# A change to a kernel

A Trainium2 kernel in Tile. Each change is traced through the code before it is run; then its result is given, and at the end why.

## The inputs

The reference program's inputs, by name, type and shape:

~~~text
x: float32 [4, 192, 128, 128]
L0_conv_w_qkv: float32 [768, 192, 1, 1]
L0_conv_w_dw: float32 [768, 1, 3, 3]
L0_conv_w_proj: float32 [192, 192, 1, 1]
L0_conv_w_fc1: float32 [12, 192, 1, 1]
L0_conv_b_fc1: float32 [12]
L0_conv_w_fc2: float32 [192, 12, 1, 1]
L0_conv_b_fc2: float32 [192]
L0_conv_temperature: float32 [8, 1, 1]
L1_conv_pos_w: float32 [192, 1, 3, 3]
L1_conv_pos_b: float32 [192]
L1_conv_qkv_w: float32 [576, 192]
L1_conv_proj_w: float32 [192, 192]
~~~

## The kernel

This version passes the check below. Parts that the changes do not touch are left out, as marked.

~~~python
from contextlib import ExitStack
import concourse.bass as bass
import concourse.tile as tile
from concourse import mybir
from concourse._compat import with_exitstack
F32 = mybir.dt.float32
BF16 = mybir.dt.bfloat16
AF = mybir.ActivationFunctionType
ALU = mybir.AluOpType
AX = mybir.AxisListType
B, C, H, W = 4, 192, 128, 128
HEADS0 = 8
# ... lines 13 to 15 left out
HALF = 96
G = 64
NG = 3
RB = 4
NB = H // RB
PX = RB * W
RING = 12
RING_V = 16
SPARE = 3
NT = 9
HD1 = 32
ROW = NG * 4 * NT
PARTED = (slice(0, 60), slice(64, 112))
QR = 28
STRIP = 32
ENGINES = "PE DVE POOL ACT SP DMA".split()
class Schedule:
    LATENCY = 0.2
    def __init__(self, change, change_rank):
        self.ops, self.pools = [], {}
        self.change, self.change_rank = change, change_rank
    def add(self, engine, rank, cost, run, after=(), shape=None, latency=LATENCY):
        op = dict(engine=engine, rank=rank, cost=cost, run=run, shape=shape, latency=latency, seq=len(self.ops))
        op.update(after=list(after), first=[], users=[], issued=[])
        self.ops.append(op)
        return op
    def hold(self, pool, bufs, first, last):
        self.pools.setdefault((pool, bufs), []).append((first, last))
    def order(self):
        import heapq
        for (_, bufs), held in self.pools.items():
            held.sort(key=lambda h: (h[0]["rank"], h[0]["seq"]))
            for i, (first, _) in enumerate(held):
                if i >= bufs:
                    first["after"] += held[i - bufs][1]
                if i and held[i - 1][0] is not first:
                    first["first"].append(held[i - 1][0])
        for op in self.ops:
            op["left"] = len(op["after"]) + len(op["first"])
            for o in op["after"]:
# ... lines 56 to 69 left out
        while events:
# ... lines 71 to 75 left out
            for engine, ops in ready.items():
# ... lines 77 to 88 left out
                for o in op["users"]:
                    release(o, end + op["latency"] * (o["engine"] != engine))
# ... lines 91 to 93 left out
def runs(n, dy, size, reflect):
    p, i = divmod(n, NB)
    out = []
    for o in range(RB):
        r = i * RB + o + dy
        if not 0 <= r < H:
            if not reflect:
                continue
            r = -r if r < 0 else 2 * (H - 1) - r
        at = (p * H + r) % size
        if out and out[-1][2] + out[-1][1] == o:
            nxt = out[-1][0] + out[-1][1]
            if nxt % size == at and nxt < size + SPARE:
                out[-1][1] += 1
                continue
        out.append([at, 1, o])
    return out
def reached(n, dy):
    p, i = divmod(n, NB)
    rows = [i * RB + o + dy for o in range(RB)]
    return {p * NB + (-r if r < 0 else 2 * (H - 1) - r if r >= H else r) // RB for r in rows if -4 < r < H + 3}
# ... lines 115 to 117 left out
    def tile(self, shape, dtype, tag, name):
        at = self.given * self.width % self.whole.shape[1]
        self.given += 1
        return self.whole[:, at : at + self.width]
SINGLE = tuple(tuple((r, 1) for r in range(4)) for _ in range(4))
PAIRED = (((0, 2), (2, 2)), ((0, 2), (2, 1), (3, 1)), ((0, 2), (2, 2)), ((0, 1), (1, 2), (3, 1)))
class Rows:
# ... lines 125 to 135 left out
        first, j = self.place(t)
# ... lines 137 to 146 left out
    def spread_taps(self, t, copy):
        band, few = self.bands[t % 3], self.few[t]
        for i in range(4):
            group = slice(i * STRIP, (i + 1) * STRIP)
            copy(band[group, :, :, :, 1 : STRIP - 1], few[:, :, :, :, 1 : STRIP - 1])
            for e, m in ((i, 0), ((i + 1) % 4, STRIP - 1)):
                copy(band[group, e, :, :, m : m + 1], few[:, e, :, :, m : m + 1])
    def first_taps(self):
        for t in range(3):
            self.load_taps(t)
        for t, copy in enumerate((self.nc.vector.tensor_copy, self.nc.scalar.copy, self.nc.gpsimd.tensor_copy)):
            self.spread_taps(t, copy)
    def load_rows(self, t, pieces):
        first, j = self.place(t)
# ... lines 161 to 165 left out
        for e, r, n in pieces:
            c0 = first + j + e * (CH0 // 4)
            to = (r + e) % 4 * STRIP
            self.nc.sync.dma_start(
                self.u[t][to : to + n * STRIP, e].rearrange("p c w -> p (c w)"),
# ... lines 171 to 181 left out
class Stage:
    def __init__(self, ctx, tc, prefix, sbuf, psum, pools={}, change=(0.13, 0.05)):
        self.nc, self.bufs = tc.nc, {**sbuf, **psum}
        self.schedule, self.tiles, self.written, self.readers = Schedule(*change), {}, {}, {}
        self.pools = dict(pools)
        for n, k in self.bufs.items():
            if n in pools:
                continue
            space = dict(space=bass.MemoryType.PSUM) if n in psum else {}
            self.pools[n] = ctx.enter_context(tc.tile_pool(name=prefix + n, bufs=k, **space))
    def hold(self, tag, first, *last):
        self.schedule.hold(tag, self.bufs[tag], first, list(last))
    def tile(self, tag, key, shape=(128, PX), dtype=F32):
        t = self.tiles[key] = self.pools[tag].tile(list(shape), dtype, tag=tag, name="_".join(map(str, key)))
        return t
    def fill(self, kind, m, n, size, op):
        op["after"] += self.readers.get((kind, m, n - size // RB), [])
        self.written[kind, m, n] = [op]
    def read(self, kind, m, n, dy, op):
        for b in reached(n, dy):
            if b // NB == n // NB:
                op["after"] += self.written[kind, m, b]
                self.readers.setdefault((kind, m, b), []).append(op)
    def repeat(self, ring, kind, m, n, size, rank=None):
        if n * RB % size:
            return
        run = lambda: self.nc.scalar.copy(ring[m][:, size : size + SPARE, :], ring[m][:, 0:SPARE, :])
        after = self.written[kind, m, n] + self.readers.get((kind, m, n - size // RB), [])
        rank = after[0]["rank"] + 0.01 if rank is None else rank
        self.written[kind, m, n].append(self.schedule.add("ACT", rank, 0.55, (run,), after))
    def run(self, tc):
        with tc.manual_schedule():
            for op in self.schedule.order():
                f, *args = op["run"]
                f(*args)
def rows3(t):
    return t.rearrange("p (r w) -> p r w", w=W)
SMALL = "same same_row fold fold_rows ones ident temp".split()
FULL, COLS, ROWS, QUADS, QUARTERS = "128x128", "128x64", "64x128", "128x32", "64x64"
HALVES = [slice(0, G), slice(G, 128)]
EXTRA = 2 * B * CH0 + B
SM = EXTRA + B * 2 * CH0
# ... lines 224 to 230 stand in the diff
    "shared_pair": (-10.5337, 0),
    "first_half0_0": (-11.0801, 0),
    "second_half0_0": (-9.1745, 0),
    "qkev0_0": (-12.2520, 0),
    "qkst0_0": (-12.2622, 0),
    "first_half1_0": (-10.6217, 0),
    "second_half1_0": (-11.4242, 0),
    "qkev1_0": (-12.1789, 0),
    "qkst1_0": (-5.5430, 0),
    "first_half2_0": (-10.7952, 0),
    "second_half2_0": (-8.3455, 0),
    "qkev2_0": (-12.1932, 0),
    "qkst2_0": (-19.1101, 0),
    "first_half_v_0": (-10.8873, 0),
# ... lines 245 to 271 left out
    "tap": (-12.1176, 0),
    "vst0": (-11.5571, 0),
    "centre1": (-9.3757, 0),
    "side": (-10.4725, 0.19535),
    "side_sum": (-11.0068, 0.00009),
    "vst1": (-12.1054, 0),
}
PLACES = {
    "loads": (0.5697, 0),
    "h_product0": (-0.8250, 0),
    "h_evict0": (0.7179, 0),
    "h_product1": (-0.2901, 0),
    "h_evict1": (4.5043, 0),
    "h_product2": (-0.7755, 0),
    "h_evict2": (-0.2139, 0),
    "centre": (5.7183, 0),
    "tap": (2.8884, 0.19030),
# ... lines 289 to 294 stand in the diff
    "side2": (1.6271, 0.00019),
    "side_rows2": (1.4785, 0),
    "side_sum1": (10.8296, 0),
    "side_sum2": (5.4172, 0),
    "kv0": (1.7866, 0.00185),
    "kvev0": (-0.0330, 0.01478),
    "kv1": (3.2540, 0.00019),
    "kvev1": (-2.0029, 0),
    "kv2": (2.4499, 0),
    "kvev2": (1.1258, 0),
    "query0": (2.8659, 0),
    "prod0": (2.9696, 0),
    "query1": (3.3887, 0),
    "prod1": (3.0988, 0),
# ... lines 309 to 314 left out
    "top": (6.6680, 0),
    "below": (5.0643, 0),
    "exponential": (10.6231, 0),
    "total": (-2.1855, 0),
    "divide": (3.8560, 0),
    "part0": (-5.1709, 0),
    "rest": (-2.3314, 0),
    "part1": (-0.0711, 0),
    "part2": (1.6351, 0),
    "turn": (4, 0),
# ... lines 325 to 336 left out
def channel_attention_then_dilated_attention(ctx: ExitStack, tc: tile.TileContext, d, out: bass.AP):
# ... lines 338 to 347 left out
        mix1.append(const.tile([128, C], F32, tag=f"mix1{b}", name=f"mix1{b}"))
        mix2.append(const.tile([128, C], F32, tag=f"mix2{b}", name=f"mix2{b}"))
    for p in range(B // 2):
        biases.append(const.tile([128, NG], F32, tag=f"bias{p}", name=f"bias{p}"))
    qk_dram = dram.tile([H, 2 * C, B, W], F32, tag="qk_dram", name="qk_dram")
    v_dram = dram.tile([B // 2, 128, H, 2, W], F32, tag="v_dram", name="v_dram")
    v2_dram = dram.tile([B, G, H, W], F32, tag="v2_dram", name="v2_dram")
    wts2, xv_p = (ctx.enter_context(tc.tile_pool(name=n, bufs=1)) for n in ("p2w", "p2xv"))
    lent = xv_p.tile([128, XV * PX], F32, tag="lent", name="lent")
    with ExitStack() as early:
        band_p, u_p, few_p = (
            early.enter_context(tc.tile_pool(name=n, bufs=k)) for n, k in (("pab", 1), ("pau", 2), ("pax", 2))
        )
        rows = Rows(nc, d["bands"], qk_dram, few_p, band_p, u_p, lent)
# ... lines 362 to 375 left out
        def load_mix(b):
            nc.sync.dma_start(mix2[b][0:G], d["wp2"])
# ... lines 378 to 387 left out
def project(tc, x, load, other_loads, ahead, dwv, sums, qk_dram, v_dram, v2_dram):
    nc = tc.nc
    with ExitStack() as ctx:
        wts = ctx.enter_context(tc.tile_pool(name="p1w", bufs=1))
        wx, wx2 = (load(wts, n) for n in ("wx", "wx2"))
        stage = Stage(ctx, tc, "p1", dict(xt=4, xs=2, us=6, v=3, v2=3, side=3, ring=1), dict(pu=6, pa=1), change=(0.2, 3.9276))
        rings = stage.pools["ring"]
        vboth = rings.tile([128, RING + SPARE, 2, W + 2], F32, tag="vboth", name="vboth")
        ring = [vboth[:, :, 0], vboth[:, :, 1]]
        ring.append(rings.tile([128, RING + SPARE, W + 2], F32, tag="ring2", name="ring2"))
        for r in ring:
            nc.gpsimd.memset(r[:, :, 0 : W + 2 : W + 1], 0.0)
        stored = plan_projection(nc, stage, x, wx, wx2, dwv, vboth, ring, sums, qk_dram, v_dram, v2_dram)
        for t in range(3):
            for e in range(4):
                for r, n in (SINGLE if t else PAIRED)[e]:
                    run = (ahead.load_rows, t, [(e, r, n)])
                    stage.schedule.add("SP", -99 + t, 0.6, run, stored)
        for i, run in enumerate(other_loads):
            stage.schedule.add("SP", 8 + i, 0.5, run)
        stage.run(tc)
def plan_projection(nc, stage, x, wx, wx2, dwv, vboth, ring, sums, qk_dram, v_dram, v2_dram):
    add, hold, tile_of, tiles = stage.schedule.add, stage.hold, stage.tile, stage.tiles
    mm = nc.tensor.matmul
    flat = lambda a: a.rearrange("c h w -> c (h w)")
    def place(n):
        p, i = divmod(n, NB)
        return 2 * p, slice(i * RB, (i + 1) * RB)
    def loads(n):
        im0, rows = place(n)
        t = tile_of("xt", ("xt", n), (128, 3, PX))
        nc.sync.dma_start(t[:, 0:2, :], x[im0 : im0 + 2, 0:128, rows, :].rearrange("b c h w -> c b (h w)"))
        for im in range(2):
            nc.sync.dma_start(t[HALVES[im], 2, :], flat(x[im0 + im, 128:C, rows, :]))
        if n % 2:
            other = tile_of("xs", ("xs", n))
            for im in range(2):
                nc.sync.dma_start(other[HALVES[1 - im]], flat(x[im0 + im, 128:C, rows, :]))
    def first_half(n, mt):
        for im in range(2):
            pu = tile_of("pu", ("pu", n, mt, im))
            mm(pu, wx[:, mt * 128 : (mt + 1) * 128], tiles["xt", n][:, im, :], start=True, stop=False)
    def second_half(n, mt):
        for im in range(2):
            w = wx2[HALVES[im], mt * 128 : (mt + 1) * 128]
            mm(tiles["pu", n, mt, im], w, tiles["xt", n][HALVES[im], 2, :], start=False, stop=True)
    def shared_pair(n):
        for e in range(2):
            to = tile_of("pu", ("pu", n + e, 3, 2))
            of = tiles["xs", n + 1] if e else tiles["xt", n][:, 2, :]
            for im in range(2):
                half = HALVES[(im + e) % 2]
                mm(to[HALVES[im]], wx2[half, 2 * C + 128 :], of[half], start=True, stop=False)
    def shared_tile(n):
        for im in range(2):
            to = tiles["pu", n, 3, 2][HALVES[im]]
            mm(to, wx[:, 2 * C + 128 :], tiles["xt", n][:, im, :], start=False, stop=True)
    def qk_evict(n, mt, im):
        us = tiles.get(("us", n, mt)) or tile_of("us", ("us", n, mt), (128, RB, 2, W))
        nc.scalar.copy(us[:, :, im, :], rows3(tiles.pop(("pu", n, mt, im))))
    def qk_store(n, mt):
        im0, rows = place(n)
        nc.sync.dma_start(
            qk_dram[rows, mt * 128 : (mt + 1) * 128, im0 : im0 + 2, :].rearrange("h c b w -> c h (b w)"),
            tiles.pop(("us", n, mt)).rearrange("p h b w -> p h (b w)"),
        )
    def v_evict(n, m):
        at = n * RB % RING
        nc.scalar.copy(ring[m][:, at : at + RB, 1 : W + 1], rows3(tiles.pop(("pu", n, 3, m))))
    by_row = lambda a: a.rearrange("p r b w -> p (r b) w")
    def centre(n, shared):
        at = n * RB % RING
        if shared:
            to, of = rows3(tile_of("v2", ("v", n, True))), ring[2][:, at : at + RB, 1 : W + 1]
        else:
            to, of = tile_of("pa", ("pa", n), (128, RB, 2, W)), vboth[:, at : at + RB, :, 1 : W + 1]
            to, of = by_row(to), by_row(of)
        nc.scalar.activation(to, of, AF.Copy, scale=dwv[:, 2 if shared else 0, 4:5])
    def tap(n, t, last):
        acc = tiles["pa", n]
        to = tile_of("v", ("v", n, False), (128, RB, 2, W)) if last else acc
        for at, length, o in runs(n, t // 3 - 1, RING, False):
            nc.vector.scalar_tensor_tensor(
                by_row(to[:, o : o + length]),
                by_row(vboth[:, at : at + length, :, t % 3 : t % 3 + W]),
                dwv[:, 0, t : t + 1],
                by_row(acc[:, o : o + length]),
                ALU.mult,
                ALU.add,
            )
    def side(n, t):
        to = tile_of("side", ("side", n, t))
        for at, length, o in runs(n, t // 3 - 1, RING, False):
            nc.scalar.activation(
# ... lines 482 to 484 left out
                scale=dwv[:, 2, t : t + 1],
            )
    def side_sum(n, t):
        v, z = rows3(tiles["v", n, True]), rows3(tiles.pop(("side", n, t)))
        reach = runs(n, t // 3 - 1, RING, False)
        rows = slice(reach[0][2], reach[-1][2] + reach[-1][1])
        nc.gpsimd.tensor_add(v[:, rows, :], v[:, rows, :], z[:, rows, :])
    def v_store(n, shared):
        im0, rows = place(n)
# ... lines 494 to 498 left out
        for im in range(2):
# ... lines 500 to 511 left out
    def at(name, n, k=0):
        first, step = PLACES1.get(name) or PLACES1[f"{name}_{n % 2}"]
        return n + first + step * k
    load_ops, pairs, stored = {}, {}, []
    def plan_products(n):
        if n % 2 == 0:
            for m in (n, n + 1):
                load_ops[m] = add("SP", at("loads", m), 0.5, (loads, m), latency=6.0)
            two = [load_ops[n], load_ops[n + 1]]
# ... lines 521 to 542 left out
        last = add("PE", at("shared1", n), 0.86, (shared_tile, n), [shared], COLS)
# ... lines 544 to 557 left out
        for im in range(2):
# ... lines 559 to 561 left out
        for im in range(2):
            w = wx2[HALVES[im], 2 * C : 2 * C + 128]
            mm(tiles["pu", n, 3, im], w, tiles["xt", n][HALVES[im], 2, :], start=False, stop=True)
    def plan_conv(n):
        prev = first = add("ACT", at("centre0", n), 1.1, (centre, n, False), latency=0.3)
        for j, t in enumerate(AROUND):
            prev = add("DVE", at("tap", n, j), 1.24, (tap, n, t, j == 7), [prev])
# ... lines 569 to 575 left out
        prev = first = add("ACT", at("centre1", n), 0.66, (centre, n, True))
        stage.read("u", 2, n, 0, first)
        for j, t in enumerate(AROUND):
            sd = add("ACT", at("side", n, j), 0.64, (side, n, t))
            stage.read("u", 2, n, t // 3 - 1, sd)
            prev = add("POOL", at("side_sum", n, j), 1.28, (side_sum, n, t), [sd, prev])
# ... lines 582 to 590 left out
def gate_bias(nc, st, ps_g, p, xsum, xcol, xrow, wl, wl2, dwl, fc1T, bfc1, fc2T, bfc2, wprojI, wprojT, bias):
# ... lines 592 to 594 left out
    sums = lambda name: ps_g.tile([128, SM], F32, tag="sm", name=name)
# ... lines 596 to 599 left out
    reach = small([128, 3, 3, 3], "reach")
# ... lines 601 to 610 left out
    for im in range(2):
        half = slice(im * G, (im + 1) * G)
        pl = sums(f"pl{p}_{im}")[:HALF, : 2 * NT].rearrange("p (m t) -> p m t", m=2)
        for m in range(2):
            cols = slice(m * HALF, (m + 1) * HALF)
# ... lines 616 to 637 left out
    for im in range(2):
        half = slice(im * G, (im + 1) * G)
        for to, cols in ((pb[:, im : im + 1], slice(0, 128)), (pb[half, 2:3], slice(128, C))):
# ... lines 641 to 643 left out
def channel_attention(tc, d, load, qk_dram, mix1, mix2, rows, gates):
    nc = tc.nc
    with ExitStack() as ctx:
# ... lines 647 to 652 left out
        def bank(name, shape):
            taken.append(name)
            of = ps_x if len(taken) % 7 == 0 and len(taken) > 14 else ps_c
            return of.tile(shape, F32, tag="pc", name=name)
# ... lines 657 to 664 left out
        def convolve(band, u, e, c, pc, dx):
            to, of = shifted(dx)
# ... lines 667 to 679 left out
        def squares(hd, which, stats):
            flat = stats.rearrange("p b c s -> p (b c) s")
# ... lines 682 to 704 left out
        def cut_convolved(hd, edges, us, taps):
            pcut = {edge: bank(f"pcut{hd}_{edge}", [128, B, W]) for edge in edges}
            for dx in (1, 0, 2):
                to, of = shifted(dx)
# ... lines 709 to 721 left out
        def cut_kept(edge, pcut, us):
            s_cut = us[edge][:, 0].rearrange("p (b w) -> p b w", w=W)
            nc.scalar.copy(s_cut, pcut[edge])
            return s_cut
        def cut_turned(hd, edge, s_cut):
# ... lines 727 to 730 left out
            of = turned.rearrange("p b (k h c) -> p (b k) h c", k=2, h=2)[:, :, :, :CH0]
            nc.scalar.copy(
                cut.rearrange("p b k (h c) -> p (b k) h c", h=2), of[:, :, ::-1, :] if edge % 2 else of
            )
            return cut
        def cut_squares(cut, sums, done):
# ... lines 737 to 739 left out
            for which, sq in enumerate(sums):
# ... lines 741 to 744 left out
        def products(hd, q, sq, k, sk, us, taps, done):
            gram = bank(f"gram{hd}", [128, B, W])[:, :, : 2 * CH0]
            cuts, two = [], 2 * CH0
            pcut = {}
            for b in range(B):
                for v in range(W // 4):
                    if (b, v) == (1, W // 8) and mixes:
                        mixes.pop()()
                    if (b, v) == (3, W // 8):
                        sums = ps_s.tile([128, SM], F32, tag="sm", name=f"sm{hd}")
                        extra = sums[:two, EXTRA:].rearrange("p (b c) -> p b c", b=B)
                        for im in range(B):
                            for edge, cut in enumerate(cuts):
# ... lines 758 to 760 left out
                    for e in range(2):
                        pair = lambda a: a[:, b, 2 * v + e].rearrange("p c w -> p (c w)")
                        nc.tensor.matmul(
                            gram[e * G : e * G + two, b, :], pair(q), pair(k), start=v == 0, stop=v == W // 4 - 1
# ... lines 765 to 772 left out
            own = st.tile([two, B, CH0], F32, tag="own", name=f"own{hd}")
            other = st.tile([two, B, CH0], F32, tag="other", name=f"other{hd}")
            for r, to in enumerate((own, other)):
                pick_row = small["same_row"][:, r : r + 1].unsqueeze(1).to_broadcast([two, B, CH0])
                mine = extra.rearrange("p b (h r c) -> p b h r c", h=2, r=2)[:, :, :, r, :]
                by_half = lambda a: a.rearrange("p b (h c) -> p b h c", h=2)
                nc.vector.tensor_mul(by_half(to), mine, by_half(pick_row))
            nc.vector.tensor_add(own, own, other)
            kept = st.tile([128, B, CH0, 2], F32, tag="kept", name=f"kept{hd}")
            for e in range(2):
                rows = slice(e * G, e * G + two)
                nc.vector.tensor_mul(
                    kept[rows],
                    gram[rows].rearrange("p b (c w) -> p b c w", w=2),
                    small["same"][rows].unsqueeze(1).unsqueeze(1).to_broadcast([two, B, CH0, 2]),
                )
                nc.vector.reduce_sum(part[rows], kept[rows].rearrange("p b c w -> p (b c) w"), axis=AX.X)
            sm = sums[:CH0]
            nc.tensor.matmul(
                sm[:, B * CH0 : 2 * B * CH0], small["ones"][:, :CH0], sk.rearrange("p b c -> p (b c)"), start=True, stop=True
            )
            for b in range(B):
                nc.tensor.matmul(
                    sm[:, 2 * B * CH0 + b : 2 * B * CH0 + b + 1], sq[:, b, :], small["ones"][:, :1], start=True, stop=True
                )
            nc.tensor.matmul(sm[:, : B * CH0], small["fold"], part, start=True, stop=False)
            nc.tensor.matmul(
                sm[:, : B * CH0], small["fold_rows"], own.rearrange("p b c -> p (b c)"), start=False, stop=True
            )
            by_image = lambda a: a.rearrange("p (b c) -> p b c", b=B)
            nc.vector.tensor_copy(logits[:, :, hd % 2, :CH0], by_image(sm[:, : B * CH0]))
            nc.vector.tensor_copy(nk[:, :, hd % 2, :], by_image(sm[:, B * CH0 : 2 * B * CH0]))
            nc.vector.tensor_copy(nq[:, :, hd % 2], sm[:, 2 * B * CH0 : EXTRA])
        def finish(hd):
# ... lines 807 to 817 left out
            top, tot = (fin.tile([CH0, B], F32, tag=t, name=f"{t}{hd}") for t in ("top", "tot"))
            nc.vector.tensor_reduce(top, rows, AX.X, ALU.max)
            nc.vector.tensor_sub(rows, rows, wide(top))
# ... lines 821 to 826 left out
        def mix(hd):
            low = min(max(128 - hd * CH0, 0), CH0)
            pm = ps_s.tile([128, SM], F32, tag="sm", name=f"pm{hd}")[:, :C]
            for b in range(B):
                mine = slice(b * STRIP, (b + 1) * STRIP)
# ... lines 832 to 834 left out
            for b in range(B):
# ... lines 836 to 838 left out
                if low < CH0:
                    at = G + hd * CH0 + low - 128
                    nc.gpsimd.dma_start(mix2[b][at : at + CH0 - low], mixed[first + low : first + CH0])
        opening, pending, mixes = [gate(ps_s) for gate in gates], [], []
        def step(works):
            while works:
                try:
                    return next(works[0])
                except StopIteration:
                    works.pop(0)
# ... lines 849 to 851 left out
        def head(hd):
            fulls, stats = [], []
            for which, pool in enumerate((q_p, k_p)):
                fulls.append(pool.tile([128, B, W // 2, CH0, 2], F32, tag="conv", name=f"conv{which}_{hd}"))
                stats.append(st.tile([128, B, CH0, 6], F32, tag=f"stats{which}", name=f"stats{which}_{hd}"))
            order = sorted((0.75 * n + k, n, dx) for n in range(2 * CH0) for k, dx in enumerate((1, 0, 2)))
            pcs, sums = {}, []
            for _, n, dx in order:
                which, j, e = n // CH0, n % CH0 // 4, n % 4
                if dx == 1:
                    pcs[n] = bank(f"pc{hd}_{n}", [128, B, W])
# ... lines 863 to 866 left out
                evicted(fulls[which], stats[which], e * (CH0 // 4) + j, pcs.pop(n))
# ... lines 868 to 885 left out
        with tc.manual_schedule(engines={mybir.EngineType.PE, mybir.EngineType.SP, mybir.EngineType.Pool}):
# ... lines 887 to 890 left out
            while pending:
                step(pending)
            for left in mixes:
                left()
def second_pass(tc, x, w2, xv_p, mix1, mix2, biases, v_dram, v2_dram, out):
    nc = tc.nc
    with ExitStack() as ctx:
        pool = lambda name, bufs, **kw: ctx.enter_context(
            tc.tile_pool(name=name, bufs=bufs, **kw)
        )
        stage = Stage(
            ctx,
            tc,
            "p2",
# ... lines 905 to 911 stand in the diff
        add, hold, tile_of, tiles = stage.schedule.add, stage.hold, stage.tile, stage.tiles
        fill, read, repeat, written = stage.fill, stage.read, stage.repeat, stage.written
        rings = pool("p2r", 1)
        wp1, wq1, wq2, wkv, wkv2, wo, wo2, posw, posb, pick, order, spread, unit = (w2[n] for n in SECOND)
        nc.vector.tensor_scalar_add(posw[:, :, 4], posw[:, :, 4], 1.0)
        def ring_of(name, rows, width):
            return rings.tile([128, rows + SPARE, width], F32, tag=name, name=name)
        hboth = rings.tile([128, RING + SPARE, 2, W + 2], F32, tag="hboth", name="hboth")
        hring = [hboth[:, :, 0], hboth[:, :, 1], ring_of("hring2", RING, W + 2)]
        kring = [ring_of(f"kring{g}", RING, W + 2 * g + 2) for g in range(NG)]
        vring = [ring_of(f"vring{g}", RING_V, W + 2 * g + 2) for g in range(NG)]
        for r in hring:
            nc.gpsimd.memset(r[:, :, 0 : W + 2 : W + 1], 0.0)
        def at(name, n, k=0):
            first, step = PLACES[name]
            return n + first + step * k
        mm = nc.tensor.matmul
        def loads(n, j, im):
            p, i = divmod(n, NB)
            rows = slice(i * RB, (i + 1) * RB)
            flat = lambda a: a.rearrange("c h w -> c (h w)")
            t = tile_of("xv", ("xv", n, j, im))
            if j < 2:
                of = v_dram[p, :, rows, im, :] if j else x[2 * p + im, 0:128, rows, :]
                nc.sync.dma_start(rows3(t), of)
                return
            for e, of in enumerate((x[2 * p + im, 128:C], v2_dram[2 * p + im])):
                nc.sync.dma_start(t[HALVES[e]], flat(of[:, rows, :]))
        def h_product(n, m, j):
            p = n // NB
            ps = tile_of("pc", ("ph", n, m)) if j == 0 else tiles["ph", n, m]
            for im in range(2):
# ... lines 944 to 946 left out
                to, cols = (ps, slice(0, 128)) if m < 2 else (ps[HALVES[im]], slice(128, C))
                mm(to, w[:, cols], tiles["xv", n, j, im], start=j == 0, stop=j == 2)
        def h_evict(n, m):
            at = n * RB % RING
            nc.scalar.activation(
                hring[m][:, at : at + RB, 1 : W + 1],
                rows3(tiles.pop(("ph", n, m))),
                AF.Identity,
                bias=biases[n // NB][:, m : m + 1],
            )
        def plan_h(n):
            loaded = [
                [add("SP", at("loads", n, j), 0.1, (loads, n, j, im), latency=6.0) for im in range(2)]
# ... lines 960 to 962 left out
            for m in range(3):
                us, shape = (0.86, FULL) if m < 2 else (0.96, COLS)
                ops = [add("PE", at(f"h_product{m}", n, j), us, (h_product, n, m, j), shape=shape) for j in range(3)]
                for j, op in enumerate(ops):
                    op["after"] += ops[j - 1 : j] if j else []
                    for im in range(2):
                        if m in (im, 2):
                            op["after"].append(loaded[j][im])
                            used[j][im].append(op)
                ev = add("ACT", at(f"h_evict{m}", n), 0.62, (h_evict, n, m), [ops[2]])
                fill("h", m, n, RING, ev)
                repeat(hring, "h", m, n, RING)
                hold("pc", ops[0], ev)
            for j in range(3):
# ... lines 977 to 998 stand in the diff
        def moved(n, k, t):
# ... lines 1000 to 1015 stand in the diff
            for at, length, o in runs(n, ty - 1, RING, False):
                nc.scalar.activation(
                    rows3(to[:, tx, :])[:, o : o + length, :],
                    hring[2][:, at : at + length, tx : tx + W],
                    AF.Identity if (ty, tx) == (1, 1) else AF.Copy,
                    bias=posb[:, 2:3] if (ty, tx) == (1, 1) else 0.0,
                    scale=posw[:, 2, 3 * ty + tx : 3 * ty + tx + 1],
                )
        def side_rows(n, ty):
            reach = runs(n, ty - 1, RING, False)
            px = slice(reach[0][2] * W, (reach[-1][2] + reach[-1][1]) * W)
            nc.gpsimd.dma_start(
                tiles["side", n, 1][:, :, px], tiles.pop(("side", n, ty))[:, :, px], accum_op=ALU.add
            )
        def side_sum(n, tx):
            three = tiles["side", n, 1]
            if tx == 1:
                y = tile_of("y2", ("y", n, 2))
                nc.gpsimd.tensor_add(y, three[:, 0, :], three[:, 1, :])
                return
            y = tiles["y", n, 2]
            nc.gpsimd.tensor_add(y, y, tiles.pop(("side", n, 1))[:, 2, :])
        def summed_by_transfer(rank, us, run, after):
            issue = add("POOL", rank, 0.7, run, after)
# ... lines 1040 to 1060 stand in the diff
                for tx in range(3):
                    sd = add("ACT", at(f"side{ty}", n, tx), 0.72, (side, n, ty, tx), firsts.get(ty, [])[-1:])
                    read("h", 2, n, ty - 1, sd)
                    firsts.setdefault(ty, []).append(sd)
                if j:
                    after = [firsts[1][-1], firsts[ty][-1], *sums[-1:]]
                    sums.append(summed_by_transfer(at(f"side_rows{ty}", n), 5.8, (side_rows, n, ty), after))
                    hold("side", firsts[ty][0], sums[-1])
            for tx in (1, 2):
                sums.append(add("POOL", at(f"side_sum{tx}", n), 1.26, (side_sum, n, tx), sums[-1:]))
            hold("middle", firsts[1][0], sums[-1])
            return [sums[-2], two, both, [both, sums[-1]]]
        def kv_product(n, pair, j):
            w = wkv[:, pair, :]
            for im in range(2):
                key = ("pkv", n, pair, im)
                if j == 0:
                    mm(rows3(tile_of("pc", key)), w, tiles["y", n, im], start=True, stop=False)
# ... lines 1079 to 1081 left out
        def ring_rows(n, kind, g):
            ring, size = (kring, RING) if kind == "k" else (vring, RING_V)
            at = n * RB % size
            return ring, size, ring[g][:, at : at + RB, :], g + 1
        def kv_evict(n, pair, im, e, kind, g):
            _, _, rows, pad = ring_rows(n, kind, g)
            nc.scalar.copy(rows[HALVES[im], :, pad : pad + W], rows3(tiles["pkv", n, pair, im])[HALVES[e]])
        def reflect(n, kind, g):
            _, _, rows, pad = ring_rows(n, kind, g)
            nc.scalar.copy(rows[:, :, 0:pad], rows[:, :, 2 * pad : pad : -1])
            nc.scalar.copy(rows[:, :, pad + W :], rows[:, :, pad + W - 2 : W - 2 : -1])
        PAIRS = ((("k", 0), ("k", 1)), (("v", 0), ("v", 1)), (("k", 2), ("v", 2)))
        def plan_kv(n, y):
            used = []
            for pair in (0, 1, 2):
                a = add("PE", at(f"kv{pair}", n), 1.72, (kv_product, n, pair, 0), [y[2]], FULL)
                b = add("PE", at(f"kv{pair}", n, 1), 0.86, (kv_product, n, pair, 1), [a] + y[3], ROWS)
# ... lines 1099 to 1101 left out
                for im in range(2):
                    for e, (kind, g) in enumerate(groups):
# ... lines 1104 to 1106 left out
                    hold("pc", a, *(ops[-1] for ops in evs))
                for e, (kind, g) in enumerate(groups):
# ... lines 1109 to 1112 left out
                    bd = add("ACT", u, 0.45, (reflect, n, kind, g), evs[e] + evs[e][0]["after"])
# ... lines 1114 to 1116 left out
        def windows(ring, size, n, g, t):
            dil = g + 1
            dy, dx = (t // 3 - 1) * dil, (t % 3) * dil
            for at, length, o in runs(n, dy, size, True):
                yield ring[g][:, at : at + length, dx : dx + W], slice(o * W, (o + length) * W)
        def query(n, g, j):
            q = tile_of("q", ("q", n, g)) if j == 0 else tiles["q", n, g]
# ... lines 1124 to 1127 left out
            for im in range(2):
                mm(rows3(q[HALVES[im]]), wq1[:, g * G : (g + 1) * G], tiles["y", n, im], start=True, stop=False)
        def prod(n, g, ty):
            to = tile_of("prod", ("prod", n, g, ty), (128, 3, PX))
            for win, px in windows(kring, RING, n, g, 3 * ty):
                three = bass.AP(tensor=win.tensor, offset=win.offset, ap=[win.ap[0], [g + 1, 3], *win.ap[1:]])
                q = rows3(tiles["q", n, g][:, px])
                nc.vector.tensor_mul(
                    to[:, :, px].rearrange("p t (r w) -> p t r w", w=W),
# ... lines 1137 to 1139 left out
        def pick_sums(n, row):
            sc = tile_of("sc", ("sc", n)) if row == 0 else tiles["sc", n]
            for k in range(4 * row, min(4 * row + 4, NG * NT)):
                quad = k % 4
                mm(
                    sc[quad * 32 : (quad + 1) * 32, :],
# ... lines 1146 to 1150 left out
        def plan_scores(n, y):
            prods, used, picks = [], [], []
            for g in range(NG):
                a = add("PE", at(f"query{g}", n), 1.0, (query, n, g, 0), [y[2]], COLS)
                b = add("PE", at(f"query{g}", n, 1), 0.45, (query, n, g, 1), [a] + y[3], QUARTERS)
                used += [a, b]
                mine = []
                for ty in range(3):
                    op = add("DVE", at(f"prod{g}", n, ty), 1.67, (prod, n, g, ty), [b])
                    read("k", g, n, (ty - 1) * (g + 1), op)
                    mine.append(op)
                hold("q", a, *mine)
                prods += mine
            for row in range(7):
                of = prods[4 * row // 3 : min(4 * row + 3, NG * NT - 1) // 3 + 1]
                op = add("PE", at(f"pick{row % 2 * (row < 6)}", n, row // 2), 0.86, (pick_sums, n, row), of, QUADS)
                op["after"] += picks[-1:]
                picks.append(op)
            for k, op in enumerate(prods):
                hold("prod", op, picks[(3 * k + 2) // 4])
            return used, picks
        nh = RB * NG
        taps = lambda a: a.rearrange("p (q t) -> p q t", t=NT)
        wide = lambda a: a.unsqueeze(2).to_broadcast([128, 4 * nh, NT])
        parts = [rings.tile([128, nh, NT, 3, 4], BF16, tag=f"parts{k}", name=f"parts{k}") for k in range(1)]
# ... lines 1176 to 1183 stand in the diff
            s_sb = tiles.pop(("s_sb", n))
            st = tiles["st", n] = tile_of("sc", ("st", n))[:, : 4 * nh * NT]
            for r in range(RB):
                mm(st[:, r * ROW : (r + 1) * ROW], s_sb[:, r * W : (r + 1) * W], order, start=True, stop=True)
        def top(n):
            nc.vector.tensor_reduce(tile_of("mx", ("mx", n), (128, 4 * nh)), taps(tiles["st", n]), AX.X, ALU.max)
        def below(n):
            nc.vector.tensor_sub(taps(es[n % len(es)]), taps(tiles.pop(("st", n))), wide(tiles.pop(("mx", n))))
        def exponential(n):
            e = taps(es[n % len(es)])
            nc.scalar.activation(e, e, AF.Exp, scale=HD1**-0.5)
        def total(n):
            sm = tile_of("sm", ("sm", n), (128, 4 * nh))
            nc.vector.reduce_sum(sm, taps(es[n % len(es)]), axis=AX.X)
            nc.vector.reciprocal(sm, sm)
        def divide(n):
            e = taps(es[n % len(es)])
            nc.gpsimd.tensor_mul(e, e, wide(tiles.pop(("sm", n))))
        def part0(n):
            nc.scalar.copy(part(n, 0), whole(n))
        def rest(n):
            nc.gpsimd.tensor_sub(whole(n), whole(n), part(n, 0))
        def part1(n):
            nc.scalar.copy(part(n, 1), whole(n))
# ... lines 1208 to 1222 stand in the diff
                op = add(engine, at(run.__name__, n), us, (run, n), chain[-1:], shape)
                chain.append(op)
                return op
            s = then("ACT", 0.58, evicted_scores)
# ... lines 1227 to 1250 stand in the diff
            ex = tile_of("ex", ("ex", n, g, ty), (128, 3, PX))
            e_sb = tiles["e_sb", n].rearrange("p (r g) w -> p r g w", g=NG)[:, :, g, :]
            for t in range(3 * ty, 3 * ty + 3):
                half = PARTED[t % 2]
                mm(rows3(ex[:, t % 3, :]), spread[half, t, :], e_sb[half], start=True, stop=True)
        def term(n, g, ty):
            ex = tiles.pop(("ex", n, g, ty))
            to = tile_of("term" if ty else "first", ("term", n, g, ty), (128, 3, PX))
            for win, px in windows(vring, RING_V, n, g, 3 * ty):
                three = bass.AP(tensor=win.tensor, offset=win.offset, ap=[win.ap[0], [g + 1, 3], *win.ap[1:]])
                by_row3 = lambda a: a[:, :, px].rearrange("p t (r w) -> p t r w", w=W)
                nc.vector.tensor_mul(by_row3(to), by_row3(ex), three)
        def term_sum(n, g, k):
            add_to = nc.gpsimd.tensor_add
            first = tiles["term", n, g, 0]
            if k < 2:
                add_to(first, first, tiles.pop(("term", n, g, k + 1)))
            elif k == 2:
                add_to(tile_of("acc", ("acc", n, g)), first[:, 0, :], first[:, 1, :])
            else:
                acc = tiles["acc", n, g]
                add_to(acc, acc, tiles.pop(("term", n, g, 0))[:, 2, :])
        def out_product(n, m, g):
            if g == 0:
                for e in range(2 - m):
                    tile_of("pc", ("po", n, m, e))
            acc = tiles["acc", n, g]
            if m:
                for half in HALVES:
                    mm(tiles["po", n, 1, 0][half], wo2[half, g, :], acc[half], start=g == 0, stop=g == NG - 1)
                return
            for im in range(2):
                half = HALVES[im]
                mm(tiles["po", n, 0, im], wo[half, g, :], acc[half], start=g == 0, stop=g == NG - 1)
        def out_evict(n, m, e):
            nc.scalar.copy(tile_of("o", ("o", n, m, e)), tiles.pop(("po", n, m, e)))
        def store(n, m, e):
            p, i = divmod(n, NB)
            rows = slice(i * RB, (i + 1) * RB)
            o = tiles.pop(("o", n, m, e))
# ... lines 1291 to 1295 left out
        def plan_mixed(n, w):
            sums, spreads = [], []
            for g in range(NG):
                terms, prev = [], []
                for ty in range(3):
                    k = 3 * g + ty
                    ex = add("PE", at("expand", n, k), 0.48, (expand, n, g, ty), w, ROWS)
                    tm = add("DVE", at("term", n, k), 1.67, (term, n, g, ty), [ex])
                    read("v", g, n, (ty - 1) * (g + 1), tm)
                    hold("ex", ex, tm)
                    spreads.append(ex)
                    terms.append(tm)
                    if ty:
                        prev = [add("POOL", at("term_sum", n, 4 * g + ty - 1), 3.5, (term_sum, n, g, ty - 1), [tm, *(prev or terms[:1])])]
                        hold("term", tm, prev[0])
                for i in (2, 3):
                    prev.append(add("POOL", at("term_sum", n, 4 * g + i), 1.3, (term_sum, n, g, i), prev[-1:]))
                hold("first", terms[0], prev[-1])
                sums.append((prev[-2], prev[-1]))
            hold("e_sb", w[0], *spreads)
            used = []
            for m in range(2):
                ops = []
                for g in range(NG):
                    after = [sums[g][1]] + ops[-1:]
                    u = at(f"out{m}", n, g)
                    us, shape = (0.45, QUARTERS) if m else (0.87, ROWS)
                    ops.append(add("PE", u, us, (out_product, n, m, g), after, shape))
                used += ops
                for e in range(2 - m):
                    ev = add("ACT", at(f"outev{m}", n, e), 0.58, (out_evict, n, m, e), ops[-1:])
                    hold("pc", ops[0], ev)
                    st = add("SP", at(f"store{m}", n, e), 0.3, (store, n, m, e), [ev], latency=5.0)
                    hold("o", ev, st)
            for g in range(NG):
                hold("acc", sums[g][0], *[op for op in used if op])
        ys, reads = {}, {}
        for n in range(2 * NB + 2):
# ... lines 1334 to 1339 left out
            if n >= 2:
                b = n - 2
                used, picks = plan_scores(b, ys[b])
                first, _, _, _ = ys.pop(b)
                hold("y", begun.pop(b), *(reads[b] + used))
                hold("y2", first, *(reads.pop(b) + used))
                plan_mixed(b, plan_softmax(b, picks))
        stage.run(tc)
def _shapes_only():
# ... lines 1349 to 1351 left out
    fold = np.zeros((2, G, CH0), f)
# ... lines 1353 to 1357 left out
    for t in range(NT):
        for h in range(4):
# ... lines 1360 to 1362 left out
            for part in range(3):
                spread[t % 2 * G + t // 2 * 12 + part * 4 + h, t, h] = 1
    import ml_dtypes
    bf = ml_dtypes.bfloat16
    return {
        "same": np.tile(np.eye(2, dtype=f), (G, 1)),
# ... lines 1369 to 1379 left out
def _laid_out(inputs):
# ... lines 1381 to 1388 left out
    def twice(w):
        g = w.reshape(NG, G, -1).transpose(1, 0, 2)
# ... lines 1391 to 1393 left out
    def rest(w):
        return np.concatenate([w[128:], w[128:]])
    def by_tile(w):
        return np.stack([w[:128], w[:128], rest(w)], axis=1)
# ... lines 1398 to 1409 left out
    out = {
        "x": a["x"],
        "wx": wx[:128],
        "wx2": rest(wx),
        "bands": bands,
        "cuttaps": np.pad(
            cuttaps.reshape(2, 2 * CH0, HEADS0, 2, 3, CH0), ((0, 0), (0, G - 2 * CH0), (0, 0), (0, 0), (0, 0), (0, STRIP - CH0))
        ).reshape(128, HEADS0, 2, 3, STRIP),
        "wl": wq[3 * C :].T[:128],
        "wl2": rest(wq[3 * C :].T),
# ... lines 1420 to 1430 left out
        "posw": by_tile(a["L1_conv_pos_w"].reshape(C, NT)),
        "posb": by_tile(a["L1_conv_pos_b"].reshape(C, 1))[:, :, 0],
# ... lines 1433 to 1458 left out
~~~

## The check

Each version is built for the chip and then run in the instruction-level simulator with its race detector on. The run must end, and the outputs must be finite and agree with the reference within bounds. A version can fail by a data race, a semaphore race, a deadlock, NaN or inf, wrong values, a read of memory that it has not written, or a refusal by the build. The simulator fills memory that was never written with NaN and refuses most reads of bytes that still belong to an earlier tile. Tile gives a tile its slot at its first write; tiles of one tag take their slots in the order in which the code first writes them, while other ready work may be reordered; a deadlock over slots is found when the kernel is built.

## Change 1, to the kernel above

~~~diff
--- before.py
+++ after.py
@@ -224,7 +224,7 @@
 XV = 8
 GATE = "wl wl2 dwl fc1T bfc1 fc2T bfc2 eye wprojT".split()
 SECOND = "wp1 wq1 wq2 wkv wkv2 wo wo2 posw posb pick order spread unit".split()
-SUMMED, MOVED, TAPS = (0, 1, 2, 6, 7, 5), (3, 8), 0.075
+SUMMED, MOVED, TAP = (0, 1, 2, 6, 7), (3, 8, 5), 0.65
 AROUND = (0, 1, 2, 6, 7, 8, 3, 5)
 PLACES1 = {
     "loads": (-10.5941, 0),
@@ -289,6 +289,7 @@
     "moved": (-0.0827, 0),
     "moved_sum0": (3.1492, 0),
     "moved_sum1": (4.7398, 0),
+    "moved_sum2": (4.7398, 0),
     "side1": (1.2593, 0.00003),
     "side0": (0.7171, 0.00011),
     "side_rows0": (2.1868, 0),
@@ -905,7 +906,7 @@
             dict(
                 xv=XV, y=3, y2=3, prod=3, middle=2, side=1, moved=1, first=2, term=2, acc=4, o=2, s_sb=1, mx=2, sm=2, e_sb=2,
             ),
-            dict(pc=2, ex=1, q=1, tp=1, sc=1),
+            dict(pc=2, ex=1, q=1, pa=1, sc=1),
             dict(xv=xv_p),
             (0.12, 1.6704),
         )
@@ -977,22 +978,27 @@
                 for im in range(2):
                     hold("xv", loaded[j][im], *used[j][im])
         by_row = lambda a: a.rearrange("p r b w -> p (r b) w")
-        def centre(n):
+        def centre(n, im):
             at = n * RB % RING
-            to, of = tile_of("y", ("y", n), (128, RB, 2, W)), hboth[:, at : at + RB, :, 1 : W + 1]
-            for im in range(2):
-                tiles["y", n, im] = to[:, :, im, :]
             nc.scalar.activation(
-                by_row(to), by_row(of), AF.Identity, bias=posb[:, 0:1], scale=posw[:, 0, 4:5]
+                rows3(tile_of("pa", ("pa", n, im))),
+                hboth[:, at : at + RB, im, 1 : W + 1],
+                AF.Identity,
+                bias=posb[:, 0:1],
+                scale=posw[:, 0, 4:5],
             )
-        def tap(n, t):
-            to = acc = tiles["y", n]
+        def tap(n, im, t, last):
+            acc = to = rows3(tiles["pa", n, im])
+            if last:
+                if not im:
+                    tile_of("y", ("y", n), (128, RB, 2, W))
+                to = tiles["y", n, im] = tiles["y", n][:, :, im, :]
             for at, length, o in runs(n, t // 3 - 1, RING, False):
                 nc.vector.scalar_tensor_tensor(
-                    by_row(to[:, o : o + length]),
-                    by_row(hboth[:, at : at + length, :, t % 3 : t % 3 + W]),
+                    to[:, o : o + length],
+                    hboth[:, at : at + length, im, t % 3 : t % 3 + W],
                     posw[:, 0, t : t + 1],
-                    by_row(acc[:, o : o + length]),
+                    acc[:, o : o + length],
                     ALU.mult,
                     ALU.add,
                 )
@@ -1000,16 +1006,16 @@
             to = tile_of("moved", ("moved", n), (128, 2, RB, 2, W)) if k == 0 else tiles["moved", n]
             for at, length, o in runs(n, t // 3 - 1, RING, False):
                 nc.scalar.activation(
-                    by_row(to[:, k, o : o + length]),
+                    by_row(to[:, min(k, 1), o : o + length]),
                     by_row(hboth[:, at : at + length, :, t % 3 : t % 3 + W]),
                     AF.Copy,
                     scale=posw[:, 0, t : t + 1],
                 )
         def moved_sum(n, k):
-            reach = runs(n, MOVED[1 - k] // 3 - 1, RING, False)
+            reach = runs(n, MOVED[k] // 3 - 1, RING, False)
             flat = lambda a: a[:, reach[0][2] : reach[-1][2] + reach[-1][1]].rearrange("p r b w -> p (r b w)")
             of = tiles["moved", n]
-            nc.gpsimd.dma_start(flat(tiles["y", n] if k else of[:, 0]), flat(of[:, 1 - k]), accum_op=ALU.add)
+            nc.gpsimd.dma_start(flat(of[:, 0] if k else tiles["y", n]), flat(of[:, 1 if k else 0]), accum_op=ALU.add)
         def side(n, ty, tx):
             key = ("side", n, ty)
             to = tile_of("middle" if ty == 1 else "side", key, (128, 3, PX)) if tx == 0 else tiles[key]
@@ -1040,21 +1046,25 @@
             return add("DMA", rank + 0.01, us, (lambda: None,), [issue], latency=2.0)
         begun = {}
         def plan_conv(n):
-            prev = first = add("ACT", at("centre", n), 1.25, (centre, n), latency=0.3)
-            for m in range(2):
-                read("h", m, n, 0, first)
-            for j, t in enumerate(SUMMED):
-                prev = add("DVE", at("tap", n, j), 1.19, (tap, n, t), [prev])
-                for m in range(2):
-                    read("h", m, n, t // 3 - 1, prev)
-            begun[n] = first
-            two, mvs = prev, []
+            last = []
+            for im in range(2):
+                prev = first = add("ACT", at("centre", n, im), 0.65, (centre, n, im), last[-1:], latency=0.3)
+                read("h", im, n, 0, first)
+                for j, t in enumerate(SUMMED):
+                    prev = add("DVE", at("tap", n, len(SUMMED) * im + j), TAP, (tap, n, im, t, j == len(SUMMED) - 1), [prev])
+                    read("h", im, n, t // 3 - 1, prev)
+                hold("pa", first, prev)
+                last.append(prev)
+            begun[n] = last[0]
+            two, mvs, both = prev, [], []
             for k, t in enumerate(MOVED):
-                mvs.append(add("ACT", at("moved", n, k), 1.15, (moved, n, k, t), mvs[-1:]))
+                mvs.append(add("ACT", at("moved", n, k), 1.15, (moved, n, k, t), (both if k == 2 else mvs)[-1:]))
                 for m in range(2):
                     read("h", m, n, t // 3 - 1, mvs[k])
-            both = summed_by_transfer(at("moved_sum0", n), 4.0, (moved_sum, n, 0), mvs)
-            both = summed_by_transfer(at("moved_sum1", n), 4.0, (moved_sum, n, 1), [both, two])
+                if k:
+                    after = [mvs[k], mvs[0], *both]
+                    both = [summed_by_transfer(at(f"moved_sum{k - 1}", n), 4.0, (moved_sum, n, k), after)]
+            both = summed_by_transfer(at("moved_sum2", n), 4.0, (moved_sum, n, 0), [*both, two])
             hold("moved", mvs[0], both)
             firsts, sums = {}, []
             for j, ty in enumerate((1, 0, 2)):
@@ -1176,8 +1186,6 @@
         es = [rings.tile([128, nh * 4 * NT], F32, tag=f"e{k}", name=f"e{k}") for k in range(1)]
         part = lambda n, s: parts[n % len(parts)][:, :, :, s, :]
         whole = lambda n: es[n % len(es)].rearrange("p (q f t) -> p q t f", f=4, t=NT)
-        across = stage.pools["tp"].tile([128, 4, W], F32, tag="tp", name="across")
-        nc.vector.memset(across, 0.0)
         def evicted_scores(n):
             nc.scalar.copy(tile_of("s_sb", ("s_sb", n)), tiles.pop(("sc", n)))
         def by_pixel(n):
@@ -1208,15 +1216,16 @@
         def part2(n):
             nc.gpsimd.tensor_sub(part(n, 2), whole(n), part(n, 1))
         def turn(n, i):
+            across = tile_of("q", ("across", n, i), (128, 4, W))
             for k in range(4):
                 of = parts[n % len(parts)][:, 4 * i + k].rearrange("p t s f -> p (t s f)")
-                for rows, cols in zip(PARTED, (slice(0, 60), slice(60, 108))):
+                for rows, cols in zip((slice(0, G), PARTED[1]), (slice(0, G), slice(60, 108))):
                     mm(across[rows, k, :], of[:, cols], unit, start=True, stop=True)
         def turned(n, i):
             if i == 0:
                 tile_of("e_sb", ("e_sb", n), (128, nh, W), BF16)
             rows = slice(0, PARTED[1].stop)
-            nc.scalar.copy(tiles["e_sb", n][rows, 4 * i : 4 * i + 4, :], across[rows])
+            nc.scalar.copy(tiles["e_sb", n][rows, 4 * i : 4 * i + 4, :], tiles.pop(("across", n, i))[rows])
         def plan_softmax(n, picks):
             chain = [picks[-1]]
             def then(engine, us, run, shape=None):
@@ -1227,24 +1236,24 @@
             hold("sc", picks[0], s)
             st = then("PE", 0.9, by_pixel, FULL)
             hold("s_sb", s, st)
-            mx = then("DVE", 0.57, top)
+            mx = then("DVE", 0.63, top)
             lo = then("DVE", 0.55, below)
             hold("sc", st, lo)
             hold("mx", mx, lo)
             then("ACT", 1.2, exponential)
-            sm = then("DVE", 0.9, total)
+            sm = then("DVE", 0.99, total)
             dv = then("POOL", 0.95, divide)
             hold("sm", sm, dv)
-            p0 = then("ACT", 0.55, part0)
-            then("POOL", 1.05, rest)
-            then("ACT", 0.55, part1)
-            p2 = then("POOL", 1.05, part2)
+            p0 = then("ACT", 0.86, part0)
+            then("POOL", 1.28, rest)
+            then("ACT", 0.86, part1)
+            p2 = then("POOL", 1.28, part2)
             stage.schedule.hold("e", len(es), lo, [p2])
             out = []
             for i in range(nh // 4):
-                a = add("PE", at("turn", n, i), 0.45, (turn, n, i), [p2], COLS)
+                a = add("PE", at("turn", n, i), 0.45, (turn, n, i), [p2, *out[-1:]], COLS)
                 out.append(add("ACT", at("turned", n, i), 0.58, (turned, n, i), [a, *out[-1:]]))
-                hold("tp", a, out[-1])
+                hold("q", a, out[-1])
             stage.schedule.hold("parts", len(parts), p0, [a])
             return out
         def expand(n, g, ty):
~~~

### Trace

1. The diff, hunk by hunk.
- Constants: `SUMMED` becomes (0,1,2,6,7), `MOVED` becomes (3,8,5), `TAP` = 0.65 replaces `TAPS`.
- `PLACES` gains `moved_sum2`.
- PSUM pools: `tp=1` becomes `pa=1`.
- `centre` and `tap` work per image on a PSUM tile `pa` of (128, 512). The last tap writes SBUF `y`.
- `moved` writes slot `min(k, 1)`. `moved_sum(k)` uses the reach of `MOVED[k]` and changed operands.
- `plan_conv`: two chains, `hold("pa")`, `begun[n] = last[0]`, three accumulating DMAs.
- The fixed tile `across` and its memset are removed.
- `turn` takes `across` from tag `q` and writes rows 0:64. `turned` pops it.
- Costs change, `turn` waits on `out[-1:]`, and `hold("tp")` becomes `hold("q")`.

2. PSUM space. `pc` 2 banks, `ex` (128,3,512) fp32 = 6 KiB = 3 banks, `q` 1, `pa` 512×4 = 2048 B = 1 bank, `sc` 1. The total is 8 banks = 16384 B, exactly the limit. `across` is 4×128×4 = 2048 B, the size of a `q` tile, so the tag does not grow. No printed line uses `TAPS`.

3. Operand legality. `centre` is a ScalarE fp32 write to PSUM. `tap` has `hboth` in SBUF, the pointer scalar `posw` in SBUF, and `acc` in PSUM. The Trainium skill, "PSUM — Partial Sum Buffer", allows VectorE one tensor input from PSUM and 4-byte writes, and both conditions hold. The operands are (128, length, 128). The accumulating DMAs are issued from `nc.gpsimd` and touch only `moved` and `y`, both SBUF.

4. Does `centre` cover `pa`? It writes all four rows, and `at = n*4 % 12` gives 0, 4, 8. Taps 0, 1, 2 (dy = −1) and tap 6 (dy = +1) update in place. Rows they skip keep the earlier sum in `pa`.

5. The last tap. `last` is `j == len(SUMMED) - 1`, so t = 7 and dy = 7//3 − 1 = +1. It writes a fresh tile from `tile_of("y", ("y", n), (128, RB, 2, W))`, and only over `runs(n, 1, RING, False)`. Does that cover all four rows?
- n = 0: r = 1..4, ring rows 1..4, one run [1,4,0]. All rows are written.
- n = 2: r = 9,10,11,12, with at = 9,10,11,0. For the fourth, `nxt` = 12, 12 % 12 == 0 and 12 < 15, so the run extends to [9,4,0]. All rows are written.
- n = 31 (p = 0, i = 31): r = 125,126,127,128. For o = 3, `not 0 <= r < H` holds and `reflect` is False, so the code takes `continue`. With at = 125 % 12 = 5, the run is [5,3,0].
- n = 63 behaves the same way.

For these two blocks the tap writes `to[:, 0:3]` only. Row 3 of `y` stays unwritten for both images, and its partial sum remains in `pa`. In the old code `centre` wrote the whole of `y`. In `plan_projection` the last tap is 5 in `AROUND`, with dy = 0, which skips no row. The diff moves 5 out of `SUMMED`, which leaves a dy = +1 tap last.

6. Who touches row 3 of `y` first? `moved_sum(n, 0)` has reach `MOVED[0]` = 3 and dy = 0, so it covers rows 0:4. It runs `dma_start(flat(tiles["y", n]), flat(of[:, 0]), accum_op=ALU.add)`. The Trainium skill, "DMA: Bandwidth & Descriptors", states that an accumulating DMA reads its destination and then writes it. It therefore reads row 3, which no instruction wrote under tile ("y", 31). With `y=3`, blocks 0 to 30 have filled every slot, so those bytes belong to an earlier `y` tile and are not fresh NaN fill. The simulator refuses such a read. If the accumulate were counted only as a write, row 3 would hold a stale sum without the centre, bias and taps, and `kv_product` and `query` would carry it to wrong values.

7. The `moved` sums.
- k = 0 (t = 3) fills slot 0 fully.
- k = 1 (t = 8, dy = +1) fills slot 1 over its reach. `moved_sum(n, 1)` adds slot 1 into slot 0 over the same reach, rows 0:3 at n = 31.
- k = 2 (t = 5, dy = 0) rewrites slot 1 fully. It is placed after `both[-1:]`, the transfer that read slot 1, and Tile adds the write-after-read wait on the tile.
- `moved_sum(n, 2)` waits on `mvs[2]`, `mvs[0]` and the first sum. `moved_sum(n, 0)` waits on `[*both, two]`.

The three accumulates are chained through the shared tile. Taps 0,1,2,6,7, the centre 4, and 3,8,5 account for all nine. `two` is image 1's last tap, which follows image 0's through `last[-1:]`.

8. Slots of `pa`. `hold("pa", first, prev)` sorts by rank. The centres rank n+5.7183 with step 0, so the two images tie and `seq` puts image 0 first. Each centre waits for the previous chain's last tap, which reads only earlier `h` rows. The chain runs forward in n. `hold("y", begun.pop(b), ...)` now starts at `last[0]`, the op that calls `tile_of("y")`, which matches the first write.

9. Tag `q` shared in one slot. The holds sort by rank: `query0` n+2.87, `query1` n+3.39, `turn` n+4 (three turns, tied, in `seq` order). The rank of `query2` lies in lines left out. The turns of block n come after `query0` of n+1 (n+3.87) and before `query1` of n+1 (n+4.39). A turn needs all `prod` ops of n, which needs `query2(n)` ranked below n+4. `prod(n+1, 0)` must also finish first. Under `prod=3` it waits for picks of n, and it reads `k` rows up to block n+2, whose `pc` holds compete with `out` products of earlier blocks. `kv0(n+2)` ranks n+3.79, `kv1(n+1)` n+4.25 and `h_product` lower. The ranks of `out0` and `out1` are left out, so a cycle through `pc` is neither shown nor excluded.

10. Coverage of `across` without the memset. The matmuls write rows 0:64 from columns 0:64 and rows 64:112 from columns 60:108. The width of `of` is 9×3×4 = 108. `turned` reads rows 0:112, all written for k = 0..3. Every matmul has `start=True, stop=True`, which clears bits and leaves data, so the four column groups survive. `expand` reads `PARTED` rows 0:60 and 64:112, so the extra rows 60:64 go unused. The output partitions start at 0 and 64. The added `out[-1:]` places the second and third turn of a block after the copy that frees the bank.

11. Weighing. The fault of steps 5 and 6 is certain on every schedule. At n = 31 the last tap skips row 3 of a fresh `y` tile, and the accumulating DMA then reads bytes still owned by an earlier tile. A slot cycle over `q` and `pc` would appear earlier, at build, but the printed ranks do not establish one. NaN is unlikely because the slot was written before. The expected result is a refused read of stale `y` bytes at the last block of the first image pair, with wrong values as the fallback.

Verdict before the run: it reads memory that it has not written, or goes out of bounds (chance of passing: 4 in 100).

### Result

The version read memory that it had not written, or went out of bounds.

~~~text
RuntimeError: Attempt to read data for sbuf tensor y_31_27545 (id: 2231) accessed memory that's potentially conflicting with
  - y_28_26600 (line 195, id: 2129)
~~~

## Trying a fix

Steps 5 and 6 found it: `y_31_27545` (id 2231) is the fresh `y` tile of block 31, whose row 3 no tap writes. With `y=3`, blocks 28 and 31 share a slot, so the accumulate meets bytes of `y_28_26600` (id 2129).

~~~diff
--- before.py
+++ after.py
@@ -225,5 +225,5 @@
 GATE = "wl wl2 dwl fc1T bfc1 fc2T bfc2 eye wprojT".split()
 SECOND = "wp1 wq1 wq2 wkv wkv2 wo wo2 posw posb pick order spread unit".split()
-SUMMED, MOVED, TAP = (0, 1, 2, 6, 7), (3, 8, 5), 0.65
+SUMMED, MOVED, TAP = (0, 1, 2, 6, 5), (3, 8, 7), 0.65
 AROUND = (0, 1, 2, 6, 7, 8, 3, 5)
 PLACES1 = {
~~~

Tap 5 has dy = 0, so the last tap fills all four rows of `y` in every block. Tap 7 becomes the third moved one; `moved` and `moved_sum` use the same reach, rows 0:3 at block 31. All nine taps still count once. The build passed with these ranks, and block n+1 was already needed by taps 6 and 8. The small risk is a later fault hidden after block 31 or a changed order. Chance of passing: 88 in 100.

The patched version passed the check.

The run confirms that a last tap with dy = 0 removes the refused read, and that the three moved sums and the shared `q` slot pass with it. It does not show the reader; the message names none. The patch cures the fault (not run on a chip) and adds no order of its own. It gives up moving tap 5: tap 7 moves instead. `tap` could also copy the skipped row from `pa`.

## Why change 1 failed

The rule comes from the code: the tap that moves the sum from `pa` to `y` must reach all four rows, or another write must carry over the rows it skips before `y` is read. The earlier kernel was protected because `centre` wrote all of `y`.

By the code, a chip would be harmed too (not run): the last image row would take the earlier block's stale values in place of the sum held in `pa`, with only the moved taps 3 and 5 added to them, since tap 8 does not reach that row.

The trace in hindsight. Steps 5 and 6 decided it. One clause of step 8 is false: the previous chain's last tap does not read only earlier `h` rows, since tap 7 has dy = +1 and, except at the last block of an image, reads the first row of the next block. This did not affect the verdict. Step 9 rested on left-out ranks for `query2`, `out0` and `out1`. The results settle that doubt: the build finished, and the patched version keeps the shared `q` tag and passes, so it has no slot cycle. Step 6 named the accumulating DMA as first reader; the message does not name it, so that stays likely. The stale-read refusal came before any wrong values, as step 11 ranked them.

To carry over. When a change makes the last tap of an accumulation chain write a freshly allocated tile, run `runs` by hand for that tap at the first and last block of an image. A tap with dy ≠ 0 skips an edge row at one of them and leaves it unwritten.
